# A change to a kernel

A Trainium2 kernel in Tile. Each change is traced through the code before it is run; then its result is given, and at the end why.

## The inputs

The reference program's inputs, by name, type and shape:

~~~text
x: float32 [16, 128, 512]
ctx_1024: float32 [16, 2048, 512]
L0_xattn_wq: float32 [512, 512]
L0_xattn_bq: float32 [512]
L0_xattn_wk: float32 [512, 512]
L0_xattn_bk: float32 [512]
L0_xattn_wv: float32 [512, 512]
L0_xattn_bv: float32 [512]
L0_xattn_wo: float32 [512, 512]
L0_xattn_bo: float32 [512]
L0_attn_in_proj_w: float32 [2048, 512]
L0_attn_conv_w: float32 [1024, 4]
L0_attn_conv_b: float32 [1024]
L0_attn_x_proj_w: float32 [64, 1024]
L0_attn_dt_proj_w: float32 [1024, 32]
L0_attn_dt_proj_b: float32 [1024]
L0_attn_A_log: float32 [1024, 16]
L0_attn_D: float32 [1024]
L0_attn_out_proj_w: float32 [512, 1024]
L0_attn_mlp_w1: float32 [2048, 512]
L0_attn_mlp_b1: float32 [2048]
L0_attn_mlp_w2: float32 [512, 2048]
L0_attn_mlp_b2: float32 [512]
L0_attn_norm1_w: float32 [512]
L0_ffn_cond: float32 [4, 2048, 256]
L0_ffn_mask: float32 [4, 2048]
L0_ffn_W_shared: float32 [512, 512]
L0_ffn_W_expert: float32 [512, 512]
L0_ffn_W_gate: float32 [512, 7]
L0_ffn_bias: float32 [512]
~~~

## The kernel

This version passes the check below. Parts that the changes do not touch are left out, as marked.

~~~python
from contextlib import ExitStack
import concourse.bass as bass
import concourse.tile as tile
from concourse import mybir
from concourse._compat import with_exitstack
from concourse.masks import make_identity
FP = mybir.dt.float32
AF = mybir.ActivationFunctionType
ALU = mybir.AluOpType
AX = mybir.AxisListType
PSUM = bass.MemoryType.PSUM
DRAM = bass.MemoryType.DRAM
P = 128
B, NQ, D, S = 16, 128, 512, 2048
H, HD = 16, 32
KC = D // P
SB = S // 512
DI, DS, DTR = 1024, 16, 32
EC = DI // P
DFF = 2048
FC = DFF // P
GB = 2
GT = GB * NQ
WS = 6
MB = 2
MT = MB * NQ
NE = 7
NH = 4
@with_exitstack
def perceiver_layer(ctx: ExitStack, tc: tile.TileContext, a: dict, out: bass.AP):
    nc = tc.nc
    const = ctx.enter_context(tc.tile_pool(name="const", bufs=1))
    dram = ctx.enter_context(tc.tile_pool(name="dram", bufs=1, space=DRAM))
    ident = const.tile([P, P], FP, tag="ident", name="ident")
    make_identity(nc, ident)
    def const_in(name, shape):
        t = const.tile(shape, FP, tag=name, name=name)
        nc.gpsimd.dma_start(t, a[name])
        return t
    def row_in(pool, name):
        t = pool.tile([P, D], FP, tag=name, name=name)
        nc.gpsimd.dma_start(t, a[name].partition_broadcast(P))
        return t
    x1d = dram.tile([B, NQ, D], FP, tag="x1d", name="x1d")
    zd = [dram.tile([NQ, D], FP, tag=f"zd{b}", name=f"zd{b}") for b in range(B)]
    xnd = [dram.tile([NQ, D], FP, tag=f"xnd{b}", name=f"xnd{b}") for b in range(B)]
    bcd = [dram.tile([2 * DS, GT], FP, tag=f"bcd{g}", name=f"bcd{g}") for g in range(B // GB)]
    mv = const.tile([P, B, 2], FP, tag="mv", name="mv")
    rstd = const.tile([P, B], FP, tag="rstd", name="rstd")
    mvz = const.tile([P, B, 2], FP, tag="mvz", name="mvz")
    def moments(pool, dst, src):
        st = pool.tile([P, 6], FP, tag="st", name="st", bufs=4)
        nc.vector.bn_stats(st, src)
        nc.vector.bn_aggr(dst, st)
    def mean_square(pool, dst, m):
        for j in range(m.shape[1]):
            mean, var = m[:, j, 0:1], m[:, j, 1:2]
            nc.vector.tensor_scalar(dst[:, j : j + 1], mean, mean, var, ALU.mult, ALU.add)
    def root_first(pool, src, eps):
        n = src.shape[1]
        v, y, t = (pool.tile([P, MB], FP, tag=k, name=k)[:, 0:n] for k in ("rv", "ry", "rt"))
        nc.vector.tensor_scalar_add(v, src, eps)
        return v, y, t
    def root_second(v, y, t):
        nc.scalar.activation(y, v, AF.Ln)
        nc.scalar.activation(y, y, AF.Exp, scale=-0.5)
    def root_third(dst, v, y, t):
        for j in range(v.shape[1]):
            dj, vj, yj, tj = (x[:, j : j + 1] for x in (dst, v, y, t))
            nc.vector.tensor_scalar(tj, yj, yj, vj, ALU.mult, ALU.mult)
            nc.vector.tensor_scalar(tj, tj, -0.5, 1.5, ALU.mult, ALU.add)
            nc.vector.tensor_scalar(dj, yj, tj, None, ALU.mult)
    def inv_sqrt(pool, dst, src, eps):
        r = root_first(pool, src, eps)
        root_second(*r)
        root_third(dst, *r)
    NG = B // GB
    NU = B * SB * 4
    LAG = 22
    Z_GATES = (20, 22, 25, 34, 36, 38, 40, 50)
    NF = B // MB
    with ExitStack() as es:
        acon = es.enter_context(tc.tile_pool(name="acon", bufs=1))
        keep = es.enter_context(tc.tile_pool(name="keep", bufs=2))
        ssm = es.enter_context(tc.tile_pool(name="ssm", bufs=2))
        psum = es.enter_context(tc.tile_pool(name="psum", bufs=1, space=PSUM))
        att = es.enter_context(ExitStack())
        pool = att.enter_context(tc.tile_pool(name="att", bufs=2))
        es.enter_context(tc.manual_schedule())
        def acon_in(name, shape, src=None):
            t = acon.tile(shape, FP, tag=name, name=name)
            nc.gpsimd.dma_start(t, a[name] if src is None else src)
            return t
        banks = [psum.tile([P, 512], FP, tag=f"s{j}", name=f"bank{j}") for j in range(4)]
        avp = psum.tile([P, 4, P], FP, tag="av", name="avp")
        hst = psum.tile([P, NH // 2, GT], FP, tag="h0", name="hst")
        pa = psum.tile([P, 2, 256], FP, tag="pa", name="pa")
        pc = psum.tile([P, 2, 256], FP, tag="pc", name="pc")
# ... lines 99 to 103 left out
        nc.vector.tensor_scalar_mul(bq, bq, scale)
        ctx_t, kts, vts, qts, prs, pts, avs, stats, xts = ({} for _ in range(9))
        wfac, cfac, held = {}, {}, {}
        def heads(ps):
            return ps.rearrange("p (k q) -> p k q", q=P)
        def halves(ps):
            return ps.rearrange("p (k q) -> p k q", q=256)
        def load_ctx(g, names=("c00", "c10", "c11", "c01")):
            for n in names:
                j, c = int(n[1]), int(n[2])
                t = pool.tile(
                    [P, 2, 256], FP, tag=n, name=f"{n}_{g}", bufs=1 if n == "c01" else 2
                )
                nc.sync.dma_start(
# ... lines 118 to 123 left out
        def load_w(i, b):
            for c in range(KC):
                t = ssm.tile([P, KC, P], FP, tag="ws", name=f"wqo{i}_{b}_{c}", bufs=WS)
                if i == 0:
                    nc.sync.dma_start(t, a["wqkvo"][i][:, :, c * P : (c + 1) * P])
                else:
                    nc.sync.dma_start(t.rearrange("p a b -> p (a b)"), a["wqkvo"][i][:, c, :])
                wts_in[i, b, c] = t
        def load_x(b):
            t = keep.tile([P, D], FP, tag="x", name=f"x{b}", bufs=4)
            nc.sync.dma_start(t, a["x"][b])
            xts[b] = t
        def reload_x(b):
            t = keep.tile([P, D], FP, tag="x", name=f"xn{b}", bufs=4)
            nc.sync.dma_start(t, xnd[b])
            xts[b] = t
        def split(u):
            return u // 16, u // 4 % 4, u % 4
        FACTORS = {
# ... lines 143 to 150 left out
        def load_factors(of, i):
            for o, j, name in ((0, 0, "a11"), (0, 1, "a12"), (1, 1, "a22"), (1, 0, "s3")):
                t = pool.tile([P, 2, 256], FP, tag=of + name, name=of + name, bufs=1)
                nc.sync.dma_start(
                    t, a["wqkvo"][i][:, 2 * j : 2 * j + 2, o * 256 : (o + 1) * 256]
                )
                wfac[of, name] = t
        def weight_sums(of):
            a11, a12, a22, s3 = (wfac[of, n] for n in ("a11", "a12", "a22", "s3"))
            for n in ("s1", "s2", "s4"):
                wfac[of, n] = pool.tile([P, 2, 256], FP, tag=of + n, name=of + n, bufs=1)
            s1, s2, s4 = (wfac[of, n] for n in ("s1", "s2", "s4"))
            nc.vector.tensor_tensor(s1, s3, a22, ALU.add)
            nc.vector.tensor_tensor(s2, s1, a11, ALU.subtract)
            nc.vector.tensor_tensor(s3, a11, s3, ALU.subtract)
            nc.vector.tensor_tensor(s4, a12, s2, ALU.subtract)
        def ctx_sums(g, names):
            b11, b12, b21, b22 = (ctx_t[g, j, c] for j in range(2) for c in range(2))
            for n in names:
                t = pool.tile([P, 2, 256], FP, tag=n, name=f"{n}_{g}", bufs=1)
                cfac[g, n] = t
                x, y = {
                    "t1": lambda: (b12, b11),
                    "t2": lambda: (b22, cfac[g, "t1"]),
                    "t3": lambda: (b22, b12),
                    "t4": lambda: (b21, cfac[g, "t2"]),
                }[n]()
                nc.gpsimd.tensor_tensor(t, x, y, ALU.subtract)
        def product(of, g, i, ps):
            w, x = FACTORS[i]
            w, x = wfac[of, w], ctx_t[g, *x] if isinstance(x, tuple) else cfac[g, x]
            l, m = (w, x) if of == "k" else (x, w)
            for r in range(2):
                for kc in range(2):
                    nc.tensor.matmul(
                        ps[:, r, :],
                        l[:, kc, r * P : (r + 1) * P],
                        m[:, kc, :],
                        start=(i in (1, 2, 5) and r == 0 and kc == 0),
                        stop=(r == 1 and kc == 1),
                        skip_group_check=True,
                    )
        def k_sum(g, o, c, pc, x):
            for r in range(2):
                hg = 2 * o + r
                if (g, hg) not in kts:
                    kts[g, hg] = pool.tile(
                        [P, 512], FP, tag=f"kt{hg}", name=f"kt{g}_{hg}", bufs=1 + (hg == 3)
                    )
                t = kts[g, hg][:, c * 256 : (c + 1) * 256]
                if pc is None:
                    nc.scalar.activation(t, x[:, r, :], AF.Identity, bias=bk[:, hg : hg + 1])
                else:
                    nc.vector.scalar_tensor_tensor(
                        t, pc[:, r, :], bk[:, hg : hg + 1], x[:, r, :], ALU.add, ALU.add
                    )
        def v_sum(g, o, c, pc, x):
            t = pool.tile([P, 2, 256], FP, tag=f"v{o}{c}", name=f"v{g}_{o}{c}", bufs=1)
            vts[g, o, c] = t
            if pc is None:
                nc.scalar.copy(t, x)
            else:
                nc.vector.tensor_tensor(t, pc, x, ALU.add)
        sums = {"k": k_sum, "v": v_sum}
        def x_products(of, g, ph, pa, pc):
            for i, ps in (((1, pa), (2, pc)), ((7, pa), (5, pc)))[ph]:
                product(of, g, i, ps)
        def hold(key, g, pa, tag):
            t = pool.tile([P, 2, 256], FP, tag=tag, name=f"{tag}{key}{g}", bufs=1)
            nc.scalar.copy(t, pa)
            held[key] = t
        def x_sums(of, g, ph, pa, pc):
            sums[of](g, ph, ph, pc, held[of])
        def y_products(of, g, ph, pa, pc):
            for i, ps in (((6, pa),), ((3, pc), (4, pa)))[ph]:
                product(of, g, i, ps)
        def y_sums(of, g, ph, pa, pc, tag="u2"):
            if ph == 0:
                hold(of + "u2", g, pa, tag)
            else:
                sums[of](g, 0, 1, pc, held[of + "u2"])
                sums[of](g, 1, 0, None, pa)
        def scores(u):
            b, sb, hg = split(u)
            for j in range(4):
                rows = slice(j * HD, (j + 1) * HD)
                nc.tensor.matmul(
                    banks[j], qts[b][rows, hg, :], kts[u // 4, hg][rows, :], start=True, stop=True
                )
            del kts[u // 4, hg]
        def maxima(u):
            b, sb, hg = split(u)
            for j in range(4):
                nc.vector.tensor_reduce(
                    stats[b][0][j][:, sb, hg : hg + 1], banks[j], AX.X, ALU.max, negate=True
                )
        def exps(u):
            b, sb, hg = split(u)
            nm, sm = stats[b]
            pr = pool.tile([P, 4, 512], FP, tag="pr", name=f"pr{u}", bufs=1)
            for j in range(4):
                h = hg * 4 + j
                nc.scalar.activation(
                    pr[:, j, :],
                    banks[j],
                    AF.Exp,
                    bias=nm[j][:, sb, hg : hg + 1],
                    accum_out=sm[:, sb, h : h + 1],
                )
            prs[u] = pr
        def turn(u, i, bank):
            ps = heads(banks[bank])
            for j in range(4):
                nc.tensor.transpose(ps[:, j, :], prs[u][:, j, i * P : (i + 1) * P], ident)
            pT = pool.tile([P, 4, P], FP, tag="pT", name="pT", bufs=4)
            if i == 2 and u % 16 > 2:
                nc.vector.tensor_copy(pT, ps)
            else:
                nc.scalar.copy(pT, ps)
            pts[u, i] = pT
        def weighted(u):
            b, sb, hg = split(u)
            for i in range(4):
                for j in range(4):
# ... lines 275 to 286 left out
            if hg == 3:
                t = keep.tile([P, 4, P], FP, tag="avs", name=f"avs{b}_{sb}", bufs=4)
                nc.scalar.copy(t, avp)
                avs[b, sb] = t
        def moments_of(b):
            moments(keep, mv[:, b, :], xts[b])
            xts[b, "r"] = root_first(keep, mv[:, b, 1:2], 1e-5)
        def root_of(b):
            root_second(*xts[b, "r"])
        def normal(b):
            x = xts[b]
            root_third(rstd[:, b : b + 1], *xts.pop((b, "r")))
            xn = keep.tile([P, D], FP, tag="aT", name="xn", bufs=1)
            nc.vector.tensor_scalar(
                xn, x, mv[:, b, 0:1], rstd[:, b : b + 1], ALU.subtract, ALU.mult
            )
            nc.gpsimd.tensor_tensor(x, x, bo, ALU.add)
            xts[b, "n"] = xn
            nm = [keep.tile([P, SB, 4], FP, tag=f"nm{j}", name=f"nm{b}_{j}") for j in range(4)]
            sm = keep.tile([P, SB, H], FP, tag="sm", name=f"sm{b}")
            stats[b] = nm, sm
        def turned(b, ps):
            xn = xts.pop((b, "n"))
            for kc in range(KC):
                nc.tensor.transpose(heads(ps)[:, kc, :], xn[:, kc * P : (kc + 1) * P], ident)
            xnT = keep.tile([P, KC, P], FP, tag="fx", name="xnT")
            nc.vector.tensor_copy(xnT, heads(ps))
            xts[b, "t"] = xnT
        def queries(b, ps):
            xnT = xts.pop((b, "t"))
            for oc in range(KC):
                wq = wts_in.pop((0, b, oc))
                for kc in range(KC):
                    nc.tensor.matmul(
                        heads(ps)[:, oc, :],
                        wq[:, kc, :],
                        xnT[:, kc, :],
                        start=(kc == 0),
                        stop=(kc == KC - 1),
                    )
            qT = pool.tile([P, KC, P], FP, tag="qT", name=f"qT{b}")
            for oc in range(KC):
                nc.scalar.activation(
                    qT[:, oc, :],
                    heads(ps)[:, oc, :],
                    AF.Identity,
                    bias=bq[:, oc : oc + 1],
                    scale=scale,
                )
            qts[b] = qT
        def joined(b):
            parts, sm = stats[b]
            nm = keep.tile([P, SB, H], FP, tag="nm", name=f"nm{b}")
            for j in range(4):
                nc.vector.tensor_copy(
                    nm.rearrange("p s (k j) -> p s k j", j=4)[:, :, :, j], parts[j]
                )
            lo = keep.tile([P, 1, H], FP, tag="lo", name="lo")
            flat = lo.rearrange("p a h -> p (a h)")
            nc.vector.tensor_reduce(flat, nm.rearrange("p s h -> p h s"), AX.X, ALU.min)
            nc.vector.tensor_tensor(nm, lo.to_broadcast([P, SB, H]), nm, ALU.subtract)
            stats[b] = nm, sm, lo, flat
        def shares(b):
            nc.scalar.activation(stats[b][0], stats[b][0], AF.Exp)
        def joined_second(b):
            nm, sm, lo, flat = stats[b]
            nc.vector.tensor_tensor(sm, sm, nm, ALU.mult)
            nc.vector.tensor_reduce(flat, sm.rearrange("p s h -> p h s"), AX.X, ALU.add)
            nc.vector.reciprocal(lo, lo)
        def joined_third(b):
            nm, sm, lo, flat = stats[b]
            stats[b] = nm
            nc.vector.tensor_tensor(nm, nm, lo.to_broadcast([P, SB, H]), ALU.mult)
        fxs = {}
        def spread_out(b, sb):
            fx = keep.tile([P, H, HD], FP, tag="fx", name="fx")
            nc.gpsimd.tensor_copy(fx, stats[b][:, sb, :].unsqueeze(2).to_broadcast([P, H, HD]))
            fxs[b, sb] = fx.rearrange("p h d -> p (h d)")
        def scaled(b, sb, ps):
            fx = fxs.pop((b, sb))
            for hg in range(4):
                nc.tensor.transpose(heads(ps)[:, hg, :], fx[:, hg * P : (hg + 1) * P], ident)
            t = avs.pop((b, sb))
            if sb == 0:
                aT = keep.tile([P, KC, P], FP, tag="aT", name="aT", bufs=1)
                avs[b] = aT
                nc.vector.tensor_tensor(aT, t, heads(ps), ALU.mult)
            else:
                nc.vector.tensor_tensor(t, t, heads(ps), ALU.mult)
                nc.gpsimd.tensor_tensor(avs[b], avs[b], t, ALU.add)
        def out_proj(aT, b, ps):
            for kc in range(KC):
                wo = wts_in.pop((3, b, kc)).rearrange("p a b -> p (a b)")
                nc.tensor.matmul(ps, aT[:, kc, :], wo, start=(kc == 0), stop=(kc == KC - 1))
        def attended(b, ps):
            aT, x = avs.pop(b), xts[b]
            out_proj(aT, b, ps)
            nc.vector.tensor_tensor(x, x, ps, ALU.add)
            nc.sync.dma_start(x1d[b], x)
            moments_of(b)
        xproj = acon_in("xproj", [P, EC, DTR + 2 * DS])
        convw = acon_in("convw", [P, EC, 4])
# ... lines 389 to 394 left out
        def bt(t):
            return t.rearrange("p (b t) -> p b t", b=GB)
        def load_win(g, i):
            t = ssm.tile([P, KC, P], FP, tag="ws", name=f"win{g}_{i}", bufs=WS)
            nc.sync.dma_start(t, a["win"][i // 4][:, :, (i % 4) * P : (i % 4 + 1) * P])
            wts_in[g, i] = t
        def load_wout(g, i, ec):
            t = ssm.tile([P, KC, P], FP, tag="ws", name=f"wout{g}_{i}_{ec}", bufs=WS)
            nc.sync.dma_start(t.rearrange("p a b -> p (a b)"), a["wout"][:, ec, :])
            wts_in[g, i, ec] = t.rearrange("p a b -> p (a b)")
        def normed(b):
            x = xts[b]
            root_third(rstd[:, b : b + 1], *xts.pop((b, "r")))
            nc.vector.tensor_scalar(
                x, x, mv[:, b, 0:1], rstd[:, b : b + 1], ALU.subtract, ALU.mult
            )
        def z_turned(b, ps):
            g, i = divmod(b, GB)
            if i == 0:
                zTs[g] = ssm.tile([P, KC, GT], FP, tag="zT", name=f"zT{g}", bufs=1)
            for kc in range(KC):
                nc.tensor.transpose(heads(ps)[:, kc, :], xts[b][:, kc * P : (kc + 1) * P], ident)
            nc.sync.dma_start(xnd[b], xts.pop(b))
            nc.scalar.copy(zTs[g][:, :, i * NQ : (i + 1) * NQ], heads(ps))
        def in_proj(g, i, ps):
            w = wts_in.pop((g, i))
            for kc in range(KC):
                nc.tensor.matmul(
                    ps, w[:, kc, :], zTs[g][:, kc, :], start=(kc == 0), stop=(kc == KC - 1)
                )
        def x_part(g, ec, ps):
            ps = ps[:, 0:GT]
            in_proj(g, ec, ps)
            t = ssm.tile([P, GT], FP, tag="xa", name=f"xa{g}_{ec}", bufs=10)
# ... lines 429 to 431 left out
            for k in (2, 1, 0):
                s = 3 - k
                nc.vector.scalar_tensor_tensor(
# ... lines 435 to 438 left out
                    ALU.mult,
                    ALU.add,
                )
            xas[g, ec] = t
        def z_part(g, ec, ps):
            ps = ps[:, 0:GT]
            in_proj(g, EC + ec, ps)
            t = ssm.tile([P, GT], FP, tag="zs", name=f"zs{g}_{ec}", bufs=16)
            nc.scalar.copy(t, ps)
            zss[g, ec] = t
        def silu_first(g, ec, ts):
            v = ts[g, ec]
            t = ssm.tile([P, GT], FP, tag="sg", name="sg", bufs=4)
            nc.scalar.activation(t, v, AF.Abs)
            nc.scalar.activation(t, t, AF.Exp, scale=-1.0)
            nc.scalar.activation(t, t, AF.Ln, bias=1.0)
            sgs.append((v, t))
        def silu_second():
            for v, t in sgs:
                nc.vector.scalar_tensor_tensor(t, v, 0.0, t, ALU.min, ALU.subtract)
        def silu_third():
            for v, t in sgs:
                nc.scalar.activation(t, t, AF.Exp)
                nc.gpsimd.tensor_tensor(v, v, t, ALU.mult)
            sgs.clear()
        def x_proj(g, ps):
            ps = ps[0 : DTR + 2 * DS, 0:GT]
            for ec in range(EC):
                nc.tensor.matmul(
                    ps, xproj[:, ec, :], xas[g, ec], start=(ec == 0), stop=(ec == EC - 1)
                )
            nc.vector.tensor_copy(xd[0 : DTR + 2 * DS, :], ps)
            nc.sync.dma_start(bcd[g], xd[DTR : DTR + 2 * DS, :])
        def load_bc(t, base):
            if 0 <= t < 32 * NG:
                g, q = t // 32, t % 4
                x = ssm.tile([P, NH, GT], FP, tag=f"bc{base}", name=f"bc{t}_{base}")
                rows = bcd[g][base + q * NH : base + (q + 1) * NH, :]
                nc.sync.dma_start(
                    x.rearrange("p n t -> p (n t)"),
                    rows.rearrange("n t -> (n t)").partition_broadcast(P),
                )
                bcs[t, base] = x
        xd = ssm.tile([P, GT], FP, tag="xd", name="xd", bufs=1)
        dtw = ssm.tile([P, P], FP, tag="dtw", name="dtw", bufs=1)
        nc.vector.memset(xd, 0.0)
        nc.vector.memset(dtw, 0.0)
        def load_dtproj(ec):
            nc.sync.dma_start(dtw[0:DTR, :], a["dtproj"][:, ec * P : (ec + 1) * P])
        def dt_first(g, ec, ps):
            ps = ps[:, 0:GT]
            nc.tensor.matmul(ps, dtw, xd, start=True, stop=True)
            e = ssm.tile([P, GT], FP, tag="e", name="e", bufs=1)
            nc.scalar.activation(e, ps, AF.Abs, bias=dtb[:, ec : ec + 1])
            nc.scalar.activation(e, e, AF.Exp, scale=-1.0)
            dt = ssm.tile([P, GT], FP, tag="dt", name="dt")
            nc.vector.tensor_scalar(dt, ps, dtb[:, ec : ec + 1], 0.0, ALU.add, ALU.max)
            u = ssm.tile([P, GT], FP, tag="u", name="u", bufs=1)
            nc.gpsimd.tensor_scalar(u, e, 1.0, 1.0, ALU.mult, ALU.add)
            dts[g, ec] = dt, e, u
        def dt_second(g, ec):
            dt, e, u = dts[g, ec]
            nc.vector.scalar_tensor_tensor(e, u, 1.0, e, ALU.subtract, ALU.subtract)
            l = ssm.tile([P, GT], FP, tag="l", name="l", bufs=1)
            nc.scalar.activation(l, u, AF.Ln)
            dts[g, ec] = dt, e, l
        def dt_third(g, ec):
            dt, e, u = dts[g, ec]
            nc.gpsimd.tensor_tensor(dt, dt, e, ALU.subtract)
            nc.gpsimd.tensor_tensor(dt, dt, u, ALU.add)
            dx = ssm.tile([P, GT], FP, tag="dx", name="dx")
            nc.gpsimd.tensor_tensor(dx, dt, xas[g, ec], ALU.mult)
            dts[g, ec] = dt, dx
        def inputs(g, r):
# ... lines 513 to 515 left out
            for i in range(2):
                w = ssm.tile([P, NH // 2, GT], FP, tag="w", name=f"w{i}", bufs=4)
# ... lines 518 to 524 left out
        def states(g, r, i):
            return pc if i and 32 * (g + 1) + LAG + r >= NU - 2 else hst
        def anew(h):
            nc.vector.memset(h.rearrange("p n (b t) -> p (n b) t", b=GB)[:, :, 0:1], 0.0)
        def decays(g, r, i):
            ec, q = divmod(r, 4)
            dt, h = dts[g, ec][0], states(g, r, i)
            for k in range(NH // 2):
# ... lines 533 to 538 left out
                )
            if q == 0 and i == 1:
                x = xas[g, ec]
                nc.scalar.activation(x, x, AF.Copy, scale=dskip[:, ec : ec + 1])
        def scan(g, r, i):
            ec, q = divmod(r, 4)
            w, h = wts[g, r][i], states(g, r, i)
            flat = h.rearrange("p n t -> p (n t)")
            nc.vector.tensor_tensor_scan(
                flat, flat, w.rearrange("p n t -> p (n t)"), 0.0, ALU.mult, ALU.add
            )
            nc.vector.tensor_tensor(
                w, h, bcs[g * 32 + r, DS][:, i * NH // 2 : (i + 1) * NH // 2, :], ALU.mult
            )
            anew(h)
            if q == 0 and i == 0:
                ysum[g, ec] = w
            elif (q, i) == (0, 1):
                s = ssm.tile([P, 2, GT], FP, tag="ysum", name="ysum", bufs=1)
                nc.gpsimd.tensor_tensor(s, ysum[g, ec], w, ALU.add)
                ysum[g, ec] = s
            else:
                s = ysum[g, ec]
                nc.gpsimd.tensor_tensor(s, s, w, ALU.add)
            if (q, i) == (3, 1):
                y = ysum[g, ec][:, 0, :]
                nc.gpsimd.tensor_tensor(y, y, ysum[g, ec][:, 1, :], ALU.add)
                nc.gpsimd.tensor_tensor(y, y, xas[g, ec], ALU.add)
                nc.gpsimd.tensor_tensor(zss[g, ec], y, zss[g, ec], ALU.mult)
                del ysum[g, ec], xas[g, ec], dts[g, ec]
        def projected(g, i, ps):
            b = g * GB + i
            x = xts.pop(b)
            for ec in range(EC):
# ... lines 573 to 579 left out
                if ec + WS < EC:
                    load_wout(g, i, ec + WS)
            nc.vector.tensor_tensor(x, x, ps, ALU.add)
            moments(keep, mvz[:, b, :], x)
            if b // MB == NF - 1:
                xrs[b] = x
            else:
                nc.sync.dma_start(zd[b], x)
            done.add(b)
        fpool, fcs, xrs, hss, mTs, fTs, accs, stage, done = [], {}, {}, {}, {}, {}, {}, {}, set()
        wfs, free_banks = {}, []
        def open_ffn():
            p = es.enter_context(tc.tile_pool(name="ffn", bufs=1))
            fpool.append(p)
            def put_in(name, src, shape):
                t = p.tile(shape, FP, tag=name, name=name)
                nc.sync.dma_start(t, src)
                fcs[name] = t
            turned_pair(0)
            load_wf(0, 1, 0)
            put_in("b1", a["b1"], [P, FC])
            load_wf(0, 1, 1)
        def load_rows():
            for name in ("b2", "fbias"):
                fcs[name] = fpool[0].tile([P, D], FP, tag=name, name=name)
                nc.sync.dma_start(fcs[name], a[name].partition_broadcast(P))
            for name, n in (("wg", NE), ("wsh", D)):
                fcs[name] = fpool[0].tile([P, KC, n], FP, tag=name, name=name)
                nc.sync.dma_start(fcs[name], a[name])
        def load_wex():
            fcs["wex"] = fpool[0].tile([P, KC, D], FP, tag="wex", name="wex")
            nc.sync.dma_start(fcs["wex"], a["wex"])
        def flat(ps):
            return ps.rearrange("p k q -> p (k q)")
        def bank():
            return free_banks.pop(0)
        def give_back(*ps):
            free_banks.extend(ps)
        def seqs(m):
            return [(i, m * MB + i) for i in range(MB)]
        def load_wf(m, k, q):
            for i in range(2):
                t = fpool[0].tile([P, 1024], FP, tag="wf", name=f"wf{m}_{k}_{q}_{i}", bufs=6)
                if k == 1:
                    t = t.rearrange("p (a b) -> p a b", b=256)
                    nc.sync.dma_start(t, a["w1"][q][:, :, i * 256 : (i + 1) * 256])
                else:
                    t = t.rearrange("p (a b) -> p a b", b=512)
                    nc.sync.dma_start(t, a["w2"][:, q * 4 + i * 2 : q * 4 + i * 2 + 2, :])
                wfs[m, k, q, i] = t
        def load_normw():
            fcs["normw"] = acon.tile([P, D], FP, tag="bo", name="normw")
            nc.sync.dma_start(fcs["normw"], a["normw"].partition_broadcast(P))
        def load_z(m):
            for i, b in seqs(m):
                assert b in done
                if m:
                    xrs[b] = fpool[0].tile([P, D], FP, tag="xr", name=f"xr{b}", bufs=6)
                else:
                    xrs[b] = keep.tile([P, D], FP, tag="x", name=f"xr{b}", bufs=4)
                nc.sync.dma_start(xrs[b], zd[b])
        def load_x1(m):
            for i, b in seqs(m):
                stage[b, "x1"] = fpool[0].tile([P, D], FP, tag="x1", name=f"x1_{b}", bufs=2)
                nc.sync.dma_start(stage[b, "x1"], x1d[b])
        def small(name, shape):
            return keep.tile(shape, FP, tag=name, name=name, bufs=2)
        def z_norm(m):
            ms, r = small("ms", [P, MB]), small("rz", [P, MB])
            mean_square(keep, ms, mvz[:, m * MB : (m + 1) * MB, :])
            inv_sqrt(keep, r, ms, 1e-6)
            for i, b in seqs(m):
                nc.vector.scalar_tensor_tensor(
                    xrs[b], xrs[b], r[:, i : i + 1], fcs["normw"], ALU.mult, ALU.mult
                )
        def turned_in(src, b, key, ps=None):
            ps = bank() if ps is None else ps
            for kc in range(KC):
                nc.tensor.transpose(heads(ps)[:, kc, :], src[:, kc * P : (kc + 1) * P], ident)
            stage[b, key] = ps
        def x_turned(m, ii):
            for i in ii:
                b = m * MB + i
                turned_in(stage.pop((b, "xf")), b, "fT")
            for i in ii:
                b = m * MB + i
                fTs[b] = fpool[0].tile([P, KC, NQ], FP, tag=f"fT{i}", name=f"fT{b}")
                ps = stage.pop((b, "fT"))
                nc.vector.tensor_copy(fTs[b], heads(ps))
                give_back(ps)
        def turned_pair(m):
            t = fpool[0].tile([P, KC, MT], FP, tag="mT", name=f"mT{m}")
            mTs[m] = t
            for i, b in seqs(m):
                copy = nc.vector.tensor_copy if i else nc.scalar.copy
                ps = stage.pop((b, "mT"))
                copy(t[:, :, i * NQ : (i + 1) * NQ], heads(ps))
                give_back(ps)
        def hidden(m, q):
            ps = [bank(), bank()]
            for j in range(4):
                w = wfs[m, 1, q, j // 2]
# ... lines 682 to 690 left out
        def gelus(m, q):
            ps = stage.pop((m, q))
            t = fpool[0].tile([P, 4, MT], FP, tag="hs", name=f"hs{m}_{q}", bufs=4)
# ... lines 694 to 704 left out
        def second(m, q):
            if q == 0:
                accs[m] = [bank(), bank()]
            order = [(j, i) for j in range(4) for i in range(MB)]
            if q == 3:
                order.sort(key=lambda ji: ji[1])
            for j, i in order:
                nc.tensor.matmul(
                    accs[m][i],
                    hss[m, q][:, j, i * NQ : (i + 1) * NQ],
                    wfs[m, 2, q, j // 2][:, j % 2, :],
                    start=(q == 0 and j == 0),
                    stop=(q == 3 and j == 3),
                )
        def with_b2(m):
            for i, b in seqs(m):
                nc.gpsimd.tensor_tensor(xrs[b], xrs[b], fcs["b2"], ALU.add)
        def mlp_sum(m, ii):
            n = len(ii)
            mv2, r, ms = small("mv2", [P, n, 2]), small("r2", [P, n]), small("ms", [P, n])
            for j, i in enumerate(ii):
                x = xrs[m * MB + i]
                nc.vector.tensor_tensor(x, x, accs[m][i], ALU.add)
                give_back(accs[m][i])
                moments(keep, mv2[:, j, :], x)
            mean_square(keep, ms, mv2)
            inv_sqrt(keep, r, ms, 1e-6)
            stage[m, *ii, "r2"] = r
        def mlp_norm(m, ii):
            n, r = len(ii), stage.pop((m, *ii, "r2"))
            mv3, r3 = small("mv3", [P, n, 2]), small("r3", [P, n])
            for j, i in enumerate(ii):
# ... lines 737 to 740 left out
                )
                nc.vector.tensor_tensor(x, x, stage.pop((b, "x1")), ALU.add)
                moments(keep, mv3[:, j, :], x)
            inv_sqrt(keep, r3, mv3[:, :, 1], 1e-5)
            stage[m, *ii, "r3"] = mv3, r3
        def flat_tile(name):
            return fpool[0].tile([P, D], FP, tag="xf", name=name, bufs=4)
        def last_norm(m, ii):
            mv3, r3 = stage.pop((m, *ii, "r3"))
            for j, i in enumerate(ii):
                b = m * MB + i
                xf = flat_tile(f"xf{b}")
                nc.vector.tensor_scalar(
                    xf, xrs[b], mv3[:, j, 0:1], r3[:, j : j + 1], ALU.subtract, ALU.mult
                )
                nc.gpsimd.tensor_tensor(xrs[b], xrs[b], fcs["fbias"], ALU.add)
                stage[b, "xf"] = xf
        def gated(m, ii):
            n, ps = len(ii), stage.pop((m, *ii, "g"))
            pg = ps[:, 0 : n * 8].rearrange("p (i e) -> p i e", e=8)[:, :, 0:NE]
            gm, gs = small("gm", [P, n, 1]), small("gs", [P, n, 1])
# ... lines 762 to 768 left out
            nc.scalar.activation(sc[:, :, 0:NE], sc[:, :, 0:NE], AF.Exp)
            nc.vector.tensor_reduce(gs, sc[:, :, 0:NE], AX.X, ALU.add)
            nc.vector.reciprocal(gs, gs)
            nc.vector.tensor_tensor(
                sc[:, :, 0:NE], sc[:, :, 0:NE], gs.to_broadcast([P, n, NE]), ALU.mult
            )
            for j in range(n):
                nc.vector.max(top[:, j, :], sc[:, j, :])
            nc.vector.tensor_tensor(gs, top[:, :, 0:1], top[:, :, 1:2], ALU.add)
            nc.vector.reciprocal(gs, gs)
            nc.vector.tensor_tensor(
                top[:, :, 0:2], top[:, :, 0:2], gs.to_broadcast([P, n, 2]), ALU.mult
            )
            nc.vector.tensor_tensor(gs, top[:, :, 0:1], top[:, :, 1:2], ALU.add)
            for j, i in enumerate(ii):
                stage[m * MB + i, "gs"] = gs[:, j, :]
        def experts(m, ii, j):
            b = m * MB + ii[j]
            if j == 0:
                stage[m, *ii, "g"] = bank()
            pg = stage[m, *ii, "g"][:, j * 8 : j * 8 + NE]
            ps = [bank(), bank()]
            for t, w in zip(ps, ("wex", "wsh")):
                for kc in range(KC):
                    for o, x in ((t, w), (pg, "wg"))[: 2 if w == "wex" else 1]:
                        nc.tensor.matmul(
                            o,
# ... lines 796 to 801 left out
        def result(m, i):
            b = m * MB + i
            pe, psh = stage[b, "e"]
            r = flat_tile(f"res{b}")
            nc.vector.tensor_tensor(r, xrs[b], psh, ALU.add)
            give_back(psh)
            stage[b, "e"] = pe, r
        def result_last(m, i):
            b = m * MB + i
            pe, r = stage.pop((b, "e"))
            nc.vector.scalar_tensor_tensor(r, pe, stage.pop((b, "gs")), r, ALU.mult, ALU.add)
            give_back(pe)
            nc.sync.dma_start(out[b], r)
        units = []
        def unit(loads=(), pe=(), post=()):
            units.append(([*loads], [*pe], [*post], []))
        def call(f, *xs):
            return lambda: f(*xs)
        def turn_unit(m, loads):
            unit(
                loads,
                [call(z_norm, m)] + [lambda i=i, b=b: turned_in(xrs[b], b, "mT") for i, b in seqs(m)],
                [call(turned_pair, m)],
            )
        both = tuple(range(MB))
        def hidden_units(m):
            for q in range(4):
                unit([call(load_wf, m, 1, q)], [call(hidden, m, q)], [call(gelus, m, q)])
            if m:
                units[-4][2].append(call(mlp_norm, m - 1, both))
                units[-3][2].append(call(last_norm, m - 1, both))
                units[-1][1].insert(0, call(x_turned, m - 1, both))
        def expert_units(m):
            for i in both:
                unit((), [call(experts, m, both, i)], [call(result, m, i)])
            units[-1][2].append(call(gated, m, both))
            units[-1][2].extend(call(result_last, m, i) for i in both)
        def second_units(m):
            for q in range(4):
                unit([call(load_wf, m, 2, q)], [call(second, m, q)])
            units[-4][3].append(call(load_x1, m))
            units[-2][2].append(call(with_b2, m))
            if m < NF - 1:
                units[-1][2].append(call(mlp_sum, m, both))
        def feed(k):
            for f in (units[k + 2][0] if k + 2 < len(units) else ()):
                f()
            for f in (units[k + 1][3] if k + 1 < len(units) else ()):
                f()
            if k:
                for f in units[k - 1][2]:
                    f()
            if k < len(units):
                for f in units[k][1]:
                    f()
        for m in range(NF - 1):
            hidden_units(m)
            if m:
                expert_units(m - 1)
            second_units(m)
            if m < NF - 2:
                units[-4][3].append(call(load_z, m + 1))
                units[-3][2].append(call(z_norm, m + 1))
                units[-2][1].extend(
                    lambda i=i, b=b: turned_in(xrs[b], b, "mT") for i, b in seqs(m + 1)
                )
                units[-2][2].append(call(turned_pair, m + 1))
        units[0][0].clear()
        units[1][0].clear()
        feeds = len(units) - 1
        m = NF - 1
        units[-1][1].append(call(z_norm, m))
        turn_unit(m, ())
        units[-1][1].pop(0)
        hidden_units(m)
        second_units(m)
        for i in both:
            units[-1][1].extend(call(f, m, (i,)) for f in (mlp_sum, mlp_norm, last_norm))
        expert_units(m - 1)
        units[-1][1].insert(0, call(x_turned, m, (0,)))
        units[-1][1].append(call(x_turned, m, (1,)))
        for i in both:
            unit(
                (),
                [call(experts, m, (i,), 0)],
                [call(f, m, x) for f, x in ((gated, (i,)), (result, i), (result_last, i))],
            )
        late, after, inner, middle, loads, head, behind = ({} for _ in range(7))
        def put(where, u, f):
            where.setdefault(u, []).append(f)
        for b in range(B):
            s = 16 * b
            if b:
                put(loads, s - 8, lambda b=b: load_x(b))
                put(loads, s - 5, lambda b=b: load_w(0, b))
                put(inner, s - 7, lambda b=b: moments_of(b))
                put(middle, s - 6, lambda b=b: root_of(b))
                put(inner, s - 6, lambda b=b: normal(b))
                put(late, s - 5, lambda ps, b=b: turned(b, ps))
                put(late, s - 4, lambda ps, b=b: queries(b, ps))
            e = s + 16
            put(loads, e + 5, lambda b=b: load_w(3, b))
            put(inner, e - 1, lambda b=b: joined(b))
            put(middle, e, lambda b=b: shares(b))
            put(head, e + 1, lambda b=b: joined_second(b))
            put(head, e + 2, lambda b=b: joined_third(b))
            for sb in range(SB):
                put(inner, e + 2 + sb // 2, lambda b=b, sb=sb: spread_out(b, sb))
                put(late, e + 3 + sb // 2, lambda ps, b=b, sb=sb: scaled(b, sb, ps))
            put(late, e + 6, lambda ps, b=b: attended(b, ps))
            put(middle, e + 7, lambda b=b: root_of(b))
            put(inner, e + 7, lambda b=b: normed(b))
            put(late, e + 8, lambda ps, b=b: z_turned(b, ps))
        for g in range(NG):
            p = 32 * (g + 1)
            for ec in range(EC):
                put(loads, p + 8 + ec, lambda g=g, ec=ec: load_win(g, ec))
                put(loads, p + 8 + ec, lambda g=g, ec=ec: load_win(g, EC + ec))
                put(late, p + 9 + ec, lambda ps, g=g, ec=ec: x_part(g, ec, ps))
                put(late, p + 9 + ec, lambda ps, g=g, ec=ec: z_part(g, ec, ps))
                put(after, p + 10 + ec, lambda g=g, ec=ec: silu_first(g, ec, xas))
                put(after, p + Z_GATES[ec], lambda g=g, ec=ec: silu_first(g, ec, zss))
            put(late, p + 18, lambda ps, g=g: x_proj(g, ps))
            s = p + LAG
            for ec in range(EC):
                put(loads, s - 4 + 4 * ec, lambda ec=ec: load_dtproj(ec))
                put(behind, s - 3 + 4 * ec, lambda ps, g=g, ec=ec: dt_first(g, ec, ps))
                put(middle, s - 2 + 4 * ec, lambda g=g, ec=ec: dt_second(g, ec))
                put(inner, s - 2 + 4 * ec, lambda g=g, ec=ec: dt_third(g, ec))
            for i in range(GB):
                for ec in range(WS):
                    put(loads, s + 32 + 2 * i, lambda g=g, i=i, ec=ec: load_wout(g, i, ec))
                put(loads, s + 31 + 2 * i, lambda b=g * GB + i: reload_x(b))
                put(late, s + 33 + 2 * i, lambda ps, g=g, i=i: projected(g, i, ps))
        put(inner, NU - 3, lambda: anew(pc))
        put(loads, NU - 20, load_normw)
        put(loads, NU - 5, lambda: load_z(0))
        put(inner, NU - 3, lambda: z_norm(0))
        for i, b in seqs(0):
            put(late, NU - 1, lambda ps, b=b: turned_in(xrs[b], b, "mT", ps))
        load_x(0)
        load_factors("k", 1)
        load_ctx(0)
        load_factors("v", 2)
        load_w(3, -1)
        nc.scalar.preload_act_table_set("natural_log_exp_and_others")
        nc.scalar.activation(aneg, aneg, AF.Exp)
        nc.vector.tensor_scalar_mul(aneg, aneg, -1.0)
        bvx = keep.tile([P, KC, P], FP, tag="fx", name="bvx")
        nc.vector.tensor_copy(bvx, bv.unsqueeze(2).to_broadcast([P, KC, P]))
        ctx_sums(0, ("t1", "t2", "t3", "t4"))
        weight_sums("k")
        weight_sums("v")
        ways = (("k", pa, pc, "u2"), ("v", halves(banks[0]), halves(banks[1]), "u2v"))
        for ph in range(2):
            for of, sa, sc, tag in ways:
# ... lines 958 to 960 left out
            for of, sa, sc, tag in ways:
                y_products(of, 0, ph, sa, sc)
                y_sums(of, 0, ph, sa, sc, tag)
        ps = banks[2]
        out_proj(bvx, -1, ps)
        nc.vector.tensor_tensor(bo, bo, ps, ALU.add)
        load_w(0, 0)
        load_ctx(1)
        moments_of(0)
        root_of(0)
        normal(0)
        turned(0, banks[3])
        queries(0, banks[2])
        anew(hst)
        last = 32 * NG + LAG + 32 + 4
        fed = 0
        for u in range(last):
            live = u < NU
            g, r = divmod(u - 32 - LAG, 32)
            scans = 0 <= g < NG
            made, phase = divmod(u + 3, 4)
            makes = 0 < made < B * SB
            of, phase = ("k", "v")[phase // 2], phase % 2
            load_bc(u + 2 - 32 - LAG, 0)
            if u % 4 == 1 and made + 1 < B * SB:
                load_ctx(made + 1, ("c00", "c10", "c11"))
            if u % 4 == 2 and made + 1 < B * SB:
                load_ctx(made + 1, ("c01",))
            for f in loads.get(u, ()):
                f()
            if scans:
# ... lines 992 to 995 left out
                    fed += 1
            load_bc(u + 1 - 32 - LAG, DS)
            if u == NU + 1:
                load_rows()
            if live:
                scores(u)
            if 1 <= u <= NU:
                weighted(u - 1)
            if u == NU:
                att.close()
                give_back(flat(pa), banks[2], banks[1], flat(avp))
                open_ffn()
            if u == NU + 8:
                load_wex()
            for f in head.get(u, ()):
                f()
            if live:
                maxima(u)
            if makes:
                x_products(of, made, phase, pa, pc)
            if live:
                exps(u)
            if makes and u % 4 == 1:
                ctx_sums(made, ("t1", "t2"))
            if 0 <= u + 1 - 32 - LAG < 32 * NG:
                inputs(*divmod(u + 1 - 32 - LAG, 32))
            if makes and u % 4 == 1:
                ctx_sums(made, ("t3", "t4"))
            silu_third()
            if scans:
                scan(g, r, 0)
            if makes:
                hold(of, made, pa, "u1")
            if scans:
                decays(g, r, 1)
            if makes:
                x_sums(of, made, phase, pa, pc)
            after_turns = late.get(u, ())
            if live:
                for i in range(3 if after_turns else 4):
                    turn(u, i, i)
            if scans:
                scan(g, r, 1)
            for f in middle.get(u, ()):
                f()
            for i, f in enumerate(after_turns):
                ps = banks[(3 + i) % 4] if live else bank()
                f(ps)
                if not live:
                    give_back(ps)
            if live and after_turns:
                turn(u, 3, (3 + len(after_turns)) % 4)
            for f in behind.get(u, ()):
                ps = flat(pc) if makes else banks[2] if live else bank()
                f(ps)
                if not live:
                    give_back(ps)
            for f in after.get(u, ()):
                f()
            for f in inner.get(u, ()):
                f()
            if makes:
                y_products(of, made, phase, pa, pc)
                y_sums(of, made, phase, pa, pc)
            silu_second()
        while fed < len(units):
            feed(fed)
            fed += 1
        feed(fed)
def _layout(x, ctx_1024, **w):
    import numpy as np
    def rows(m):
        return m.reshape(-1, P, m.shape[1]).transpose(1, 0, 2)
    def chan(v):
        return v.reshape(-1, P).T
    def quarters(m):
        return np.stack([rows(m[:, i * 512 : (i + 1) * 512]) for i in range(4)])
    xa = {k[len("L0_xattn_") :]: v for k, v in w.items() if k.startswith("L0_xattn_")}
    sm = {k[len("L0_attn_") :]: v for k, v in w.items() if k.startswith("L0_attn_")}
    ff = {k[len("L0_ffn_") :]: v for k, v in w.items() if k.startswith("L0_ffn_")}
    arrays = {
        "x": x,
        "ctxT": ctx_1024.reshape(B, SB, 512, KC, P).transpose(0, 1, 4, 3, 2),
        "wqkvo": np.stack([rows(xa[k].T) for k in ("wq", "wk", "wv", "wo")]),
        "bq": chan(xa["bq"]),
        "bk": chan(xa["bk"]),
        "bv": xa["bv"],
        "bo": xa["bo"],
        "win": quarters(sm["in_proj_w"].T),
        "convw": rows(sm["conv_w"]),
        "convb": chan(sm["conv_b"]),
        "xproj": rows(sm["x_proj_w"].T),
        "dtproj": sm["dt_proj_w"].T,
        "dtb": chan(sm["dt_proj_b"]),
        "alog": rows(sm["A_log"]),
        "dskip": chan(sm["D"]),
        "wout": rows(sm["out_proj_w"].T),
        "w1": quarters(sm["mlp_w1"].T),
        "b1": chan(sm["mlp_b1"]),
        "w2": rows(sm["mlp_w2"].T),
        "b2": sm["mlp_b2"],
        "normw": sm["norm1_w"],
        "wsh": rows(ff["W_shared"].T),
        "wex": rows(ff["W_expert"].T),
# ... lines 1100 to 1103 left out
def kernel(**inputs):
# ... lines 1105 to 1110 left out
    for name, arr in laid.items():
        arrays[f"in_{name}_dram"] = arr
        args[name] = nc.dram_tensor(
            f"in_{name}_dram", arr.shape, mybir.dt.from_np(arr.dtype), kind="ExternalInput"
        ).ap()
    out = nc.dram_tensor("out_0_dram", (B, NQ, D), FP, kind="ExternalOutput").ap()
# ... lines 1117 to 1121 left out
~~~

## The check

Each version is built for the chip and then run in the instruction-level simulator with its race detector on. The run must end, and the outputs must be finite and agree with the reference within bounds. A version can fail by a data race, a semaphore race, a deadlock, NaN or inf, wrong values, a read of memory that it has not written, or a refusal by the build. The simulator fills memory that was never written with NaN and refuses most reads of bytes that still belong to an earlier tile. Tile gives a tile its slot at its first write; tiles of one tag take their slots in the order in which the code first writes them, while other ready work may be reordered; a deadlock over slots is found when the kernel is built.

## Change 1, to the kernel above

~~~diff
--- before.py
+++ after.py
@@ -341,6 +341,9 @@
                 nc.vector.tensor_copy(
                     nm.rearrange("p s (k j) -> p s k j", j=4)[:, :, :, j], parts[j]
                 )
+            stats[b] = nm, sm
+        def joined_first(b):
+            nm, sm = stats[b]
             lo = keep.tile([P, 1, H], FP, tag="lo", name="lo")
             flat = lo.rearrange("p a h -> p (a h)")
             nc.vector.tensor_reduce(flat, nm.rearrange("p s h -> p h s"), AX.X, ALU.min)
@@ -887,31 +890,34 @@
                 [call(f, m, x) for f, x in ((gated, (i,)), (result, i), (result_last, i))],
             )
         late, after, inner, middle, loads, head, behind = ({} for _ in range(7))
+        brief = set()
         def put(where, u, f):
             where.setdefault(u, []).append(f)
         for b in range(B):
             s = 16 * b
             if b:
-                put(loads, s - 8, lambda b=b: load_x(b))
+                put(loads, s - 9, lambda b=b: load_x(b))
                 put(loads, s - 5, lambda b=b: load_w(0, b))
-                put(inner, s - 7, lambda b=b: moments_of(b))
-                put(middle, s - 6, lambda b=b: root_of(b))
-                put(inner, s - 6, lambda b=b: normal(b))
-                put(late, s - 5, lambda ps, b=b: turned(b, ps))
+                put(inner, s - 8, lambda b=b: moments_of(b))
+                put(middle, s - 7, lambda b=b: root_of(b))
+                put(inner, s - 7, lambda b=b: normal(b))
+                put(late, s - 6, lambda ps, b=b: turned(b, ps))
                 put(late, s - 4, lambda ps, b=b: queries(b, ps))
             e = s + 16
             put(loads, e + 5, lambda b=b: load_w(3, b))
-            put(inner, e - 1, lambda b=b: joined(b))
-            put(middle, e, lambda b=b: shares(b))
-            put(head, e + 1, lambda b=b: joined_second(b))
-            put(head, e + 2, lambda b=b: joined_third(b))
+            put(head, e, lambda b=b: joined(b))
+            put(inner, e, lambda b=b: joined_first(b))
+            put(middle, e + 1, lambda b=b: shares(b))
+            put(head, e + 2, lambda b=b: joined_second(b))
+            put(head, e + 3, lambda b=b: joined_third(b))
             for sb in range(SB):
-                put(inner, e + 2 + sb // 2, lambda b=b, sb=sb: spread_out(b, sb))
-                put(late, e + 3 + sb // 2, lambda ps, b=b, sb=sb: scaled(b, sb, ps))
+                put(inner, e + 3 + sb // 2, lambda b=b, sb=sb: spread_out(b, sb))
+                put(late, e + 4 + sb // 2, lambda ps, b=b, sb=sb: scaled(b, sb, ps))
             put(late, e + 6, lambda ps, b=b: attended(b, ps))
             put(middle, e + 7, lambda b=b: root_of(b))
             put(inner, e + 7, lambda b=b: normed(b))
             put(late, e + 8, lambda ps, b=b: z_turned(b, ps))
+            brief.add(e + 8)
         for g in range(NG):
             p = 32 * (g + 1)
             for ec in range(EC):
@@ -1031,20 +1037,27 @@
             if makes:
                 x_sums(of, made, phase, pa, pc)
             after_turns = late.get(u, ())
+            first = not after_turns or u in brief
             if live:
-                for i in range(3 if after_turns else 4):
+                for i in range(4 if first else 3):
                     turn(u, i, i)
             if scans:
                 scan(g, r, 1)
             for f in middle.get(u, ()):
                 f()
+            n = len(after_turns)
             for i, f in enumerate(after_turns):
-                ps = banks[(3 + i) % 4] if live else bank()
+                if not live:
+                    ps = bank()
+                elif u % 2 and makes and i == n - 1 and u not in behind:
+                    ps = flat(pc)
+                else:
+                    ps = banks[(3 + i + first) % 4]
                 f(ps)
                 if not live:
                     give_back(ps)
-            if live and after_turns:
-                turn(u, 3, (3 + len(after_turns)) % 4)
+            if live and not first:
+                turn(u, 3, (3 + n) % 4)
             for f in behind.get(u, ()):
                 ps = flat(pc) if makes else banks[2] if live else bank()
                 f(ps)
~~~

### Trace

1. Hunks in order.
 - `joined` is split. The `nm` copies stay and set `stats[b] = nm, sm`; the new `joined_first` allocates `lo`, does the min and the subtract, and sets the 4-tuple. Tags: `nm`, `lo`.
 - `brief = set()` is new. `load_x`, `moments_of`, `root_of`, `normal` and `turned` move one unit earlier; `queries` stays. Tags: `x`, `st`, `rv`/`ry`/`rt`, `aT`, `nm0` to `nm3`, `sm`, `fx`.
 - `joined` moves from inner e-1 to head e. `joined_first` is at inner e, `shares` at middle e+1, `joined_second` at head e+2, `joined_third` at head e+3. `spread_out` moves to e+3 and e+4, `scaled` to e+4 and e+5. Tags: `nm0` to `nm3`, `nm`, `lo`, `sm`, `fx`, `avs`, `aT`.
 - `brief.add(e + 8)` marks the unit of `z_turned`.
 - In the main loop, units without late work or in `brief` turn all four blocks first, and late work takes `banks[(3 + i + first) % 4]`. In odd units the last late item may take `flat(pc)`.

2. Does `stats[b]` have the right form at each read? For b=0, e=16. `exps(15)` unpacks `nm, sm` at u=15. Head at u=16 runs `joined`, leaving two items. Inner 16 runs `nm, sm = stats[b]`. Middle 17 reads `stats[b][0]`, head 18 unpacks four, head 19 unpacks four and leaves `nm`, and inner 19 reads `stats[b][:, sb, :]`. Within a unit the order is head, middle, late, behind, after, inner, so every producer is before its consumer. `parts[j]` was last written by `maxima(15)`. The names hold.

3. Is the `pc` borrowing sound? In odd u, `(u + 3) % 4` is 0 or 2, so `phase` is 0. `x_products` fills pc, `x_sums` reads it, then the late item writes it, and `y_products` for phase 0 is `((6, pa),)`, which leaves pc alone. The next pc product is i=5 at the following unit; FACTORS i=5 starts with `start=True`. `u not in behind` keeps `dt_first` off the same bank. `states` picks pc only when u reaches NU-2=254, while `makes` ends when u+3 reaches 256, so at u=252. No clash here.

4. Bank rotation. At u=24 (`brief`), four turns use banks 0 to 3 and `z_turned` gets `banks[(3+0+1)%4]` = bank 0, whose transposes `turn(u,0,0)` have a copy reader before it. At u=42, `turned`, `x_part` and `z_part` make n=3: banks 3, 0, 1, then `turn(u, 3, 2)`. Tile tracks these reuses of one tile. The `brief` units are 8 mod 16; `x_part` units are 9 to 16 mod 32, `x_proj` 18, `projected` 23 and 25, so `z_turned` is alone there.

5. Tag `fx`, two slots. For b=0, `spread_out` sb 0 and 1 at inner 19, both consumed by `scaled` at late 20; sb 2 and 3 at inner 20, consumed at late 21. `xnT` for b=1 would be u=10 to 12, and for b=2 it is u=26 to 28. Never more than two. Tag `aT`, one slot: written late 20, read by `attended` at late 22; `xn` for b=2 is written at inner 25 and read at late 26. Fits.

6. Tag `avs`, `bufs=4`. Writer: `weighted(u - 1)` with `if hg == 3:` allocates and `nc.scalar.copy(t, avp)`. Trips for b=0: u-1 = 3, 7, 11, 15, so copies at u=4, 8, 12, 16. That fills four slots. The fifth, `avs1_0`, comes from u-1=19 (split gives b=1, sb=0, hg=3), at u=20.
 When does the first slot come free? Its last reader is `nc.vector.tensor_tensor(aT, t, heads(ps), ALU.mult)` in `scaled(0, 0)`. Before, this was late 19, one unit ahead of the fifth write. Now it is late e+4 = 20. Within u=20, `weighted(u - 1)` stands well before the late loop, so the code writes the fifth tile before the reader that would release the first.

7. Can anything break the wait in step 6? The ACT copy of `avs1_0` waits for the DVE multiply in `scaled(0,0)`. That multiply needs the PE transposes of `fx` into `ps`. In unit 20, `first` is False (late is not empty, 20 is not in `brief`), so PE first issues `turn(u, i, i)` for i = 0 to 2, which read `prs[20]`. `exps(20)` writes `prs[20]` on ACT, after the `avs1_0` copy in code. The Trainium skill states that ScalarE's queue is strict FIFO and that MATMULs stay in program order. With the order kept, as `tc.manual_schedule()` says by name, the loop is: ACT copy, DVE multiply, PE transposes behind `turn`, `exps` on ACT, ACT copy. No way out; a slot cycle, met while building. No other `avs` reader frees a slot earlier: sb 1 is also late 20, sb 2 and 3 late 21. Part of `weighted` is not printed, but the allocation and its copy are.

8. Tag `x`, `bufs=4`, with `load_x` one unit earlier. At u=87: x4 (loaded 55, its `z_turned` at late 88), x5 (loaded 71), `reload_x(0)` from u=85 (released after `projected` at late 87). The loads list of 87 holds `load_x(6)` (16*6-9=87), then `reload_x(1)` (54+31+2=87). That is five tiles; before, `load_x(6)` was at 88, after `reload_x(0)` was gone. `reload_x(1)` waits on the sync queue, and `projected(0,0)` sends `zd[0]` from x on that same queue later. A second cycle of the same kind, met later.

9. Weighing. The naming, pc and bank changes trace cleanly. The earliest fault is the fifth `avs` tile at u=20, before its slot is released by work that depends on it; the `x` tag repeats the pattern at u=87. Neither depends on data. The forecast is a deadlock over slots found at the build; the remaining doubt is only whether the builder would move `exps` ahead of the blocked copy.

Verdict before the run: it deadlocks (chance of passing: 4 in 100).

### Result

The version deadlocked.

~~~text
DeadlockException: Deadlock detected!
Tile c11_7_2098 (needed by I-2099, InstDMACopy from kernel.py::117) is waiting for a slot of tag 'c11' of pool 'att' (bufs=2); all of that tag's slots are held by c11_5_1429, c11_6_1755.
Tile avs1_0_2019 (needed by I-2020, InstTensorCopy from kernel.py::289) is waiting for a slot of tag 'avs' of pool 'keep' (bufs=4); all of that tag's slots are held by avs0_0_673, avs0_1_993, avs0_2_1345, avs0_3_1684.
If the tiles on a line above must be live at the same time, raise bufs= for their tag or give some of them another tag.
  line 1130, in kernel: with tile.TileContext(nc) as tc:
~~~

## Trying a fix

Steps 6 and 7 found it: avs1_0 is the fifth tile over avs0_0 to avs0_3, written before `scaled(0, 0)` at unit 20. The wait for c11_7 likely follows from the stalled products. Step 8's `x` cycle at unit 87 needs mending too.

~~~diff
--- before.py
+++ after.py
@@ -897,5 +897,5 @@
             s = 16 * b
             if b:
-                put(loads, s - 9, lambda b=b: load_x(b))
+                put(loads, s - 8, lambda b=b: load_x(b))
                 put(loads, s - 5, lambda b=b: load_w(0, b))
                 put(inner, s - 8, lambda b=b: moments_of(b))
@@ -910,8 +910,8 @@
             put(middle, e + 1, lambda b=b: shares(b))
             put(head, e + 2, lambda b=b: joined_second(b))
-            put(head, e + 3, lambda b=b: joined_third(b))
+            put(inner, e + 2, lambda b=b: joined_third(b))
             for sb in range(SB):
-                put(inner, e + 3 + sb // 2, lambda b=b, sb=sb: spread_out(b, sb))
-                put(late, e + 4 + sb // 2, lambda ps, b=b, sb=sb: scaled(b, sb, ps))
+                put(inner, e + 2 + sb // 2, lambda b=b, sb=sb: spread_out(b, sb))
+                put(late, e + 3 + sb // 2, lambda ps, b=b, sb=sb: scaled(b, sb, ps))
             put(late, e + 6, lambda ps, b=b: attended(b, ps))
             put(middle, e + 7, lambda b=b: root_of(b))
~~~

`scaled(0, 0)` returns to late 19, before `avs1_0` at unit 20, and `joined_third` still precedes `spread_out` in inner 18. `load_x(6)` at unit 88 again follows `projected` of 87, so `x` needs four slots; `moments_of` stays later in that unit. No space is added. The new risk is `scaled` in odd units borrowing `flat(pc)`, which phase 0 leaves free. Unprinted lines leave some doubt. Chance of passing: 88 in 100.

The patched version passed the check.

The pass confirms that the `avs` cycle is gone. The `load_x` hunk was not run alone, so the `x` cycle at u=87 stays unproven. The patched version was not run on a chip. The patch cures the fault, but `spread_out`, `scaled` and `load_x` return to their former units, `joined_third` now shares unit e+2 with `joined_second`, and the load shares its unit with `moments_of`. The borrowing of `flat(pc)` by `scaled` was not a new risk of the patch: change 1 already had `scaled(b, 3)` last in the odd unit e+5, where it took `flat(pc)`.

## Why change 1 failed

The rule that decides: a slot's last reader must not depend on work behind the write that needs the slot. It comes from tiles of one tag being first written in the code's order, and from engine queues that keep theirs, as they do here under `tc.manual_schedule()`. Before the change, `e + 3 + sb // 2` kept the first `scaled` a unit ahead of the next sequence's first `avs` write.

On a chip. The build stops while the instructions are being ordered, so no program exists and nothing reaches a chip.

The trace in hindsight. The forecast was right, and steps 6 and 7 decided it. A slip is in step 3: "`makes` ends when u+3 reaches 256, so at u=252". 252+3 is 255, so u=252 is the last unit with `makes` true, and it is false from u=253; the `pc` conclusion stands.

Step 7 took program order from the name `tc.manual_schedule()`, an inference; the reported deadlock bears it out. Steps 6 and 7 touch `weighted`, partly left out, but its `avs` lines are printed.

Step 8's second cycle on tag `x` recounts correctly, yet no run showed it: the message of the failing build does not name `x`, and the patched version has `load_x(6)` back at u=88, after `projected(0, 0)`.

To carry over. When a change delays the reader of a rotating tag, list the unit of each write and each last read. With N slots, and engine queues kept in the code's order as by `tc.manual_schedule()`, check that at least one of the tiles that hold them when the next tile is written can be released: its last read must neither stand behind that write in the same engine's queue nor depend on work that does. A last read that only stands later in the code, on another engine, does no harm by itself.
